# Macaron transformer block: half-step FFN, gated position-biased attention, half-step FFN

A Trainium2 kernel in raw Bass, and a series of changes to it. Each change is traced through the code, then its result is given.

The kernel runs a loop over the batch on five engine blocks, and each batch goes through `ffn_a`, attention and `ffn_b`, each behind a layer norm. The matrix products built by `product` use fp16 high and low parts accumulated in PSUM, and six 512-column slices cover `3 * HD`, so with `D` at 64 there are 16 heads. Attention first computes a row maximum per head with row 64 of `q1` at zero, then the sync engine writes the negated maximum into that row, the scores are exponentiated, and a `zrow` DMA clears the row again. The sync engine also loads `x_in`, copies the rows of `q1`, `k1`, `q2` and `k2`, and stores `x_out`. Ordering between engines is by hand-written counting semaphores whose thresholds in the batch loops grow with the batch index, and on the vector engine `link` waits for an instruction's own completion.

## The inputs

The reference program's inputs, by name, type and shape:

~~~text
L0_attn_x: float32 [8, 512, 128]
L0_attn_Wq: float32 [128, 1024]
L0_attn_Wk: float32 [128, 1024]
L0_attn_Wv: float32 [128, 1024]
L0_attn_Wproj: float32 [1024, 128]
L0_attn_q_rms_w: float32 [64]
L0_attn_k_rms_w: float32 [64]
L0_attn_omega: float32 [16]
L0_attn_u: float32 [16, 64]
L0_ffn_W1: float32 [512, 128]
L0_ffn_b1: float32 [512]
L0_ffn_W2: float32 [128, 512]
L0_ffn_b2: float32 [128]
L0_ffn_scale: float32 []
~~~

## The kernel

This version passes the check below.

~~~python
import math
from contextlib import ExitStack
import concourse.bass as bass
from concourse import mybir
ALU = mybir.AluOpType
ACT = mybir.ActivationFunctionType
AX = mybir.AxisListType
F32 = mybir.dt.float32
F16 = mybir.dt.float16
P = 128
LN_EPS = 1e-5
RMS_EPS = 1e-5
U_EPS = 1e-6
W_UP = 64.0
QKV_UP = 16.0
MASKED = -60000.0
def slopes_of(heads):
    start = 2.0 ** (-2.0 ** (-(math.log2(heads) - 3)))
    return [start * start ** i for i in range(heads)]
def macaron(nc: bass.Bass, x, Wq, Wk, Wv, Wproj, q_rms_w, k_rms_w, omega, u, W1, b1, W2, b2, scale, out):
    B, T, C = x.shape
    H, D = u.shape
    HD = H * D
    F = W1.shape[0]
    TB = T // P
    FB = F // P
    NP = H // 2
    RPT = 128 // FB
    assert C == P and T == 512 and F == 512 and D == 64 and TB == 4 and FB == 4
    REGION = {0: (0, 512), 1: (512, 384), 3: (896, 128), 2: (1024, 256)}
    SCOLS = 1280
    with ExitStack() as ctx:
        def sb(name, shape, dt=F32):
            return ctx.enter_context(nc.sbuf_tensor(name, shape, dt))
        def sem(name):
            return ctx.enter_context(nc.semaphore(name))
        ps = ctx.enter_context(nc.psum_tensor("ps", [P, 8, 512], F32))
        ps_flat = ps[:, :, :].rearrange("p a n -> p (a n)")
        ident = sb("ident", [P, P])
        ident16 = sb("ident16", [P, P], F16)
        causal16 = sb("causal16", [P, P], F16)
        causal_t16 = sb("causal_t16", [P, P], F16)
        ones = sb("ones", [P, D])
        neghalf = sb("neghalf", [P, 32])
        half = sb("half", [P, H])
        sel = sb("sel", [P, 4, P])
        jcol = sb("jcol", [P, TB])
        icol = sb("icol", [P, T])
        icol16 = sb("icol16", [P, T], F16)
        zrow = sb("zrow", [H, T], F16)
        w1s = sb("w1s", [P, F])
        w2s = sb("w2s", [P, F])
        wqkv_h = sb("wqkv_h", [P, 3 * HD], F16)
        wqkv_l = sb("wqkv_l", [P, 3 * HD], F16)
        wp_h = sb("wp_h", [P, NP, C], F16)
        wp_l = sb("wp_l", [P, NP, C], F16)
        wu = sb("wu", [P, H])
        wu_h = sb("wu_h", [P, H], F16)
        wu_l = sb("wu_l", [P, H], F16)
        b1c = sb("b1c", [P, FB])
        b2c = sb("b2c", [P, 1])
        b2half = sb("b2half", [P, 1])
        sc = sb("sc", [P, 1])
        sc_up = sb("sc_up", [P, 1])
        qw = sb("qw", [P, 1])
        kw = sb("kw", [P, 1])
        qws = sb("qws", [P, 1])
        kws = sb("kws", [P, 1])
        om = sb("om", [P, H])
        om_e = sb("om_e", [P, H])
        om_n = sb("om_n", [P, H])
        slopes = sb("slopes", [P, H])
        un = sb("un", [P, H])
        kwb = sb("kwb", [P, D])
        x_in = sb("x_in", [P, TB, C])
        x_1 = sb("x_1", [P, TB, C])
        x_2 = sb("x_2", [P, TB, C])
        x_out = sb("x_out", [P, TB, C])
        stats = sb("stats", [P, TB, 6])
        mv = sb("mv", [P, TB, 2])
        veps = sb("veps", [P, TB])
        rstd = sb("rstd", [P, TB])
        z = sb("z", [P, TB, C])
        zt_h = sb("zt_h", [P, T], F16)
        zt_l = sb("zt_l", [P, T], F16)
        od = sb("od", [P, 2, P])
        ev = sb("ev", [P, 2, F])
        w1e = sb("w1e", [P, F])
        w2e = sb("w2e", [P, F])
        w1_h = sb("w1_h", [P, F], F16)
        w1_l = sb("w1_l", [P, F], F16)
        w2_h = sb("w2_h", [P, F], F16)
        w2_l = sb("w2_l", [P, F], F16)
        hid_h = sb("hid_h", [P, FB, T], F16)
        hid_l = sb("hid_l", [P, FB, T], F16)
        o_sb = sb("o_sb", [P, T])
        sq = sb("sq", [P, 4, 512])
        ss = sb("ss", [P, TB, 32])
        ssv = sb("ssv", [P, TB, 32])
        rs = sb("rs", [P, TB, 32])
        qkn = sb("qkn", [P, 2, TB, HD])
        v = sb("v", [P, TB, HD])
        q1 = sb("q1", [P, H, T], F16)
        k1 = sb("k1", [P, H, T], F16)
        q2 = sb("q2", [P, H, T], F16)
        k2 = sb("k2", [P, H, T], F16)
        lg = sb("lg", [P, TB, H])
        lgn = sb("lgn", [P, TB, H])
        lga = sb("lga", [P, TB, H])
        lge = sb("lge", [P, TB, H])
        lgl = sb("lgl", [P, TB, H])
        sp_ = sb("sp_", [P, TB, H])
        gate = sb("gate", [P, TB, H])
        jgate = sb("jgate", [P, TB, H])
        gt = sb("gt", [P, TB, 8, H], F16)
        gtt = sb("gtt", [4 * H, T], F16)
        negm = sb("negm", [P, TB, H], F16)
        nmt = sb("nmt", [H, T], F16)
        pt = qkn[:, :, :, :].rearrange("p a t n -> p (a t n)")[:, 0:4 * SCOLS].rearrange("p (a b n) -> p a b n", a=2, b=2)
        vst = sb("vst", [P, 2, TB, 2 * D])
        rden = sb("rden", [P, T])
        yf = sb("yf", [P, T])
        y_h = sq[:, :, :].rearrange("p a n -> p (a n)").bitcast(F16).rearrange("p (a n) -> p a n", a=NP)
        y_l = sb("y_l", [P, NP, T], F16)
        wld = qkn[:, :, :, :].rearrange("p a t n -> p (a t n)")[:, 0:3 * HD]
        ub = qkn[:, :, :, :].rearrange("p a t n -> p (a t n)")[:, 3 * HD:4 * HD]
        uq = qkn[:, :, :, :].rearrange("p a t n -> p (a t n)")[:, 4 * HD:5 * HD]
        wup = qkn[:, :, :, :].rearrange("p a t n -> p (a t n)")[:, 5 * HD:8 * HD]
        wpl = v[:, 0, :].rearrange("p (a n) -> p a n", a=NP)
        wpu = v[:, 1, :].rearrange("p (a n) -> p a n", a=NP)
        w1ld = v[:, 2, 0:F].rearrange("p (a n) -> p a n", a=FB)
        w2ld = v[:, 2, F:2 * F]
        hid = qkn[:, 0, 0:2, :].rearrange("p a n -> p (a n)").rearrange("p (r n) -> p r n", n=T)
        s_wload = sem("s_wload")
        s_const = sem("s_const")
        s_unit = sem("s_unit")
        s_icol = sem("s_icol")
        s_w12_ps = sem("s_w12_ps")
        s_setup = sem("s_setup")
        s_usq = sem("s_usq")
        s_unorm = sem("s_unorm")
        s_omn = sem("s_omn")
        s_oml = sem("s_oml")
        dve_step = sem("dve_step")
        s_rows = sem("s_rows")
        s_x = sem("s_x")
        s_out = sem("s_out")
        LN = ["ffn_a", "att", "ffn_b"]
        s_var = {n: sem(f"s_var_{n}") for n in LN}
        s_rstd = {n: sem(f"s_rstd_{n}") for n in LN}
        s_z = {n: sem(f"s_z_{n}") for n in LN}
        s_zt_ps = {n: sem(f"s_zt_ps_{n}") for n in LN}
        s_zt_h = {n: sem(f"s_zt_h_{n}") for n in LN}
        s_zt_l = {n: sem(f"s_zt_l_{n}") for n in LN}
        s_o_ps = {n: sem(f"s_o_ps_{n}") for n in LN}
        s_o_sb = {n: sem(f"s_o_sb_{n}") for n in LN}
        s_ot_ps = {n: sem(f"s_ot_ps_{n}") for n in LN}
        s_x_new = {n: sem(f"s_x_new_{n}") for n in LN}
        FFN = ["ffn_a", "ffn_b"]
        s_sel_ps = {n: sem(f"s_sel_ps_{n}") for n in FFN}
        s_ev = {n: sem(f"s_ev_{n}") for n in FFN}
        s_m_ps = {n: sem(f"s_m_ps_{n}") for n in FFN}
        s_weff = {n: sem(f"s_weff_{n}") for n in FFN}
        s_wsplit = {n: sem(f"s_wsplit_{n}") for n in FFN}
        s_h_ps = {n: sem(f"s_h_ps_{n}") for n in FFN}
        s_hid = {n: sem(f"s_hid_{n}") for n in FFN}
        s_hid_h = {n: sem(f"s_hid_h_{n}") for n in FFN}
        s_hid_l = {n: sem(f"s_hid_l_{n}") for n in FFN}
        s_qkv_ps = sem("s_qkv_ps")
        s_gl_ps = sem("s_gl_ps")
        s_sq = sem("s_sq")
        s_sqsum = sem("s_sqsum")
        s_ssv = sem("s_ssv")
        s_rs = sem("s_rs")
        s_qkn = sem("s_qkn")
        s_v = sem("s_v")
        s_t_ps = sem("s_t_ps")
        s_hi = sem("s_hi")
        s_lo = sem("s_lo")
        s_dup = sem("s_dup")
        s_lg = sem("s_lg")
        s_lga = sem("s_lga")
        s_lge = sem("s_lge")
        s_lgl = sem("s_lgl")
        s_gt = sem("s_gt")
        s_gt_ps = sem("s_gt_ps")
        s_gtt = sem("s_gtt")
        s_grow = sem("s_grow")
        s_a_ps = sem("s_a_ps")
        s_a_free = sem("s_a_free")
        s_nm_ps = sem("s_nm_ps")
        s_nmt = sem("s_nmt")
        s_mrow = sem("s_mrow")
        s_zero = sem("s_zero")
        s_s_ps = sem("s_s_ps")
        s_exp = sem("s_exp")
        s_vst = sem("s_vst")
        s_pv = sem("s_pv")
        s_rden = sem("s_rden")
        s_y = sem("s_y")
        s_y_h = sem("s_y_h")
        s_y_l = sem("s_y_l")
        block = ctx.enter_context(nc.Block())
        NLOADS = 14
        def row_of(a):
            return a.rearrange("(o n) -> o n", o=1)
        @block.sync
        def _(sp):
            for i, w in enumerate((Wq, Wk, Wv)):
                sp.dma_start(wld[:, i * HD:(i + 1) * HD], w).then_inc(s_wload, 16)
            sp.dma_start(wpl, Wproj.rearrange("(a p) n -> p a n", p=P)).then_inc(s_wload, 16)
            sp.dma_start(w1ld, W1.rearrange("(a p) n -> p a n", p=P)).then_inc(s_wload, 16)
            sp.dma_start(w2ld, W2).then_inc(s_wload, 16)
            sp.dma_start(b1c[:, :], b1.rearrange("(a p) -> p a", p=P), allow_slow_non_contiguous=True).then_inc(s_wload, 16)
            sp.dma_start(b2c[:, :], b2.rearrange("(p o) -> p o", o=1)).then_inc(s_wload, 16)
            sp.dma_start(sc[:, :], row_of(scale).broadcast_to([P, 1])).then_inc(s_wload, 16)
            sp.dma_start(om[:, :], row_of(omega).broadcast_to([P, H])).then_inc(s_wload, 16)
            sp.dma_start(kwb[:, :], row_of(k_rms_w).broadcast_to([P, D])).then_inc(s_wload, 16)
            sp.dma_start(ub, row_of(u.rearrange("h d -> (h d)")).broadcast_to([P, HD])).then_inc(s_wload, 16)
            for half_ in range(2):
                sp.dma_start(qw[half_ * D:(half_ + 1) * D, :],
                             q_rms_w.rearrange("(p o) -> p o", o=1)).then_inc(s_unit, 16)
                sp.dma_start(kw[half_ * D:(half_ + 1) * D, :],
                             k_rms_w.rearrange("(p o) -> p o", o=1)).then_inc(s_unit, 16)
            sp.wait_ge(s_icol, 3)
            for h in range(H):
                sp.dma_start(q1[96:98, h, :], icol16[0:2, :]).then_inc(s_rows, 16)
            with sp.Fori(0, B) as b:
                sp.wait_ge(s_x_new["ffn_a"], b)
                sp.dma_start(x_in[:, :, :], x[b].rearrange("(t p) c -> p t c", p=P)).then_inc(s_x, 16)
                sp.wait_ge(s_hi, (b + 1) * 2 * H)
                sp.dma_start(q2[0:D, :, :], q1[0:D, :, :]).then_inc(s_dup, 16)
                sp.dma_start(k2[D:2 * D, :, :], k1[0:D, :, :]).then_inc(s_dup, 16)
                sp.wait_ge(s_gtt, b + 1)
                for r in range(4):
                    sp.dma_start(k1[96 + r:97 + r, :, :], gtt[r * H:(r + 1) * H, :]).then_inc(s_grow, 16)
                sp.wait_ge(s_nmt, b + 1)
                sp.dma_start(q1[64:65, :, :], nmt[:, :]).then_inc(s_mrow, 16)
                sp.wait_ge(s_pv, 2 + (b + 1) * NP)
                sp.dma_start(q1[64:65, :, :], zrow[:, :]).then_inc(s_zero, 16)
                sp.wait_ge(s_x_new["ffn_b"], b + 1)
                sp.dma_start(out[b].rearrange("(t p) c -> p t c", p=P), x_out[:, :, :]).then_inc(s_out, 16)
            sp.wait_ge(s_out, 16 * B)
            sp.wait_ge(s_zero, 16 * B)
        @block.gpsimd
        def _(pool):
            g = nc.gpsimd
            g.memset(ident[:, :], 0.0).then_inc(s_const, 1)
            g.memset(ident16[:, :], 0.0).then_inc(s_const, 1)
            g.memset(causal16[:, :], 0.0).then_inc(s_const, 1)
            g.memset(causal_t16[:, :], 0.0).then_inc(s_const, 1)
            g.memset(sel[:, :, :], 0.0).then_inc(s_const, 1)
            g.iota(jcol[:, :], [[P, TB]], base=-(T // 2), channel_multiplier=1,
                   allow_small_or_imprecise_dtypes=True).then_inc(s_const, 1)
            g.iota(icol[:, :], [[-1, T]], base=T // 2, channel_multiplier=0,
                   allow_small_or_imprecise_dtypes=True).then_inc(s_icol, 1)
            for t, n in ((ones, 1.0), (neghalf, -0.5), (half, 0.5)):
                g.memset(t[:, :], n).then_inc(s_const, 1)
            g.memset(zrow[:, :], 0.0).then_inc(s_const, 1)
            for h, s in enumerate(slopes_of(H)):
                last = g.memset(slopes[:, h:h + 1], s)
            last.then_inc(s_const, 1)
            pool.wait_ge(s_const, 5)
            for m in (ident, ident16):
                g.affine_select(out=m[:, :], in_=m[:, :], compare_op=ALU.not_equal, fill=1.0, base=0,
                                pattern=[[-1, P]], channel_multiplier=1).then_inc(s_const, 1)
            g.affine_select(out=causal16[:, :], in_=causal16[:, :], compare_op=ALU.is_ge, fill=MASKED, base=0,
                            pattern=[[-1, P]], channel_multiplier=1).then_inc(s_const, 1)
            g.affine_select(out=causal_t16[:, :], in_=causal_t16[:, :], compare_op=ALU.is_ge, fill=MASKED, base=0,
                            pattern=[[1, P]], channel_multiplier=-1).then_inc(s_const, 1)
            for n, first in enumerate((2, 10, 1, 9)):
                s = sel[:, n, :].rearrange("p (r e) -> p r e", r=FB)
                g.affine_select(out=s, in_=s, compare_op=ALU.not_equal, fill=1.0, base=-first,
                                pattern=[[-2, FB], [1000, RPT]], channel_multiplier=1).then_inc(s_const, 1)
            pool.wait_ge(s_const, 19)
            pool.wait_ge(s_usq, 1)
            g.tensor_tensor(un[:, :], om_n[:, :], half[:, :], ALU.pow).then_inc(s_unorm, 1)
            with pool.Fori(0, B) as b:
                def inverse_root(name):
                    pool.wait_ge(s_var[name], b + 1)
                    g.tensor_tensor(rstd[:, :], veps[:, :], neghalf[:, 0:TB], ALU.pow).then_inc(s_rstd[name], 1)
                inverse_root("ffn_a")
                inverse_root("att")
                for t in range(TB):
                    pool.wait_ge(s_ssv, b * TB + t + 1)
                    g.tensor_tensor(rs[:, t, :], ssv[:, t, :], neghalf[:, :], ALU.pow).then_inc(s_rs, 1)
                with pool.Fori(0, NP // 2) as it:
                    pool.wait_ge(s_v, (b + 1) * 2 * TB)
                    for par in range(2):
                        n = b * NP + it * 2 + par
                        pool.wait_ge(s_pv, n + 1)
                        g.tensor_copy(vst[:, par, :, :],
                                      v[:, :, bass.ds((it * 2 + par) * 2 * D, 2 * D)]).then_inc(s_vst, 1)
                inverse_root("ffn_b")
        @block.scalar
        def _(act):
            a = nc.scalar
            act.wait_ge(s_omn, 1)
            a.activation(om_e[:, :], om_n[:, :], ACT.Exp).then_inc(s_oml, 1)
            act.wait_ge(s_oml, 1)
            a.activation(om_n[:, :], om_e[:, :], ACT.Ln, bias=1.0).then_inc(s_oml, 1)
            with act.Fori(0, B) as b:
                def split_z(name):
                    act.wait_ge(s_zt_ps[name], b + 1)
                    a.activation(zt_h[:, :], ps[:, 0, :], ACT.Copy).then_inc(s_zt_h[name], 1)
                def ffn(name):
                    split_z(name)
                    for r in range(FB):
                        act.wait_ge(s_h_ps[name], b * FB + r + 1)
                        a.activation(hid[:, r, :], ps[:, 4 + r, :], ACT.Gelu, bias=b1c[:, r:r + 1],
                                     scale=1.0 / W_UP).then_inc(s_hid[name], 1)
                    act.wait_ge(s_o_ps[name], b + 1)
                    a.activation(o_sb[:, :], ps[:, 0, :], ACT.Identity, bias=b2half[:, :],
                                 scale=0.5 / W_UP).then_inc(s_o_sb[name], 1)
                def attention():
                    split_z("att")
                    for t in range(TB):
                        for c in range(6):
                            act.wait_ge(s_qkv_ps, (b * TB + t) * 6 + c + 1)
                            if c < 4:
                                act.wait_ge(s_sqsum, (b * TB + t) * 4)
                                a.activation(sq[:, c, :], ps[:, 1 + c, :], ACT.Square).then_inc(s_sq, 1)
                            else:
                                a.activation(v[:, t, (c - 4) * 512:(c - 3) * 512], ps[:, 1 + c, :],
                                             ACT.Copy).then_inc(s_v, 1)
                    act.wait_ge(s_lga, b + 1)
                    a.activation(lge[:, :, :], lga[:, :, :], ACT.Exp).then_inc(s_lge, 1)
                    act.wait_ge(s_lge, b + 1)
                    a.activation(lgl[:, :, :], lge[:, :, :], ACT.Ln, bias=1.0).then_inc(s_lgl, 1)
                    for n in range(2 * NP):
                        act.wait_ge(s_t_ps, b * 2 * NP + n + 1)
                        for hh in range(2):
                            r = slice(hh * D, (hh + 1) * D)
                            dst, w = ((q1, qws), (k1, kws))[n % 2]
                            a.activation(dst[0:D, 2 * (n // 2) + hh, :], ps[r, 1 + n % 4, :], ACT.Identity,
                                         scale=w[r, :]).then_inc(s_hi, 1)
                    with act.Fori(0, NP // 2) as it:
                        for par in range(2):
                            n = b * NP + it * 2 + par
                            act.wait_ge(s_pv, n + 1)
                            for hh in range(2):
                                act.wait_ge(s_s_ps, n * 2 + hh + 1)
                                a.activation(pt[:, par, hh, :], ps_flat[:, hh * 1536:hh * 1536 + SCOLS],
                                             ACT.Exp).then_inc(s_exp, 1)
                    act.wait_ge(s_o_ps["att"], b + 1)
                    a.activation(o_sb[:, :], ps[:, 0, :], ACT.Identity,
                                 scale=1.0 / (W_UP * QKV_UP)).then_inc(s_o_sb["att"], 1)
                ffn("ffn_a")
                attention()
                ffn("ffn_b")
        @block.tensor
        def _(pe):
            pe.wait_ge(s_const, 19)
            pe.wait_ge(s_wload, 16 * 12)
            for r in range(FB):
                pe.transpose(ps[:, 0, r * P:(r + 1) * P], w1ld[:, r, :], ident[:, :]).then_inc(s_w12_ps, 1)
            for r in range(FB):
                pe.transpose(ps[:, 1, r * P:(r + 1) * P], w2ld[:, r * P:(r + 1) * P], ident[:, :]).then_inc(s_w12_ps, 1)
            pe.wait_ge(s_setup, 1)
            pe.wait_ge(s_rows, 16 * H)
            with pe.Fori(0, B) as b:
                def product(dst, ah, al, bh, bl, first=True, last=True):
                    pe.matmul(dst, ah, bh, start=first, stop=False)
                    pe.matmul(dst, ah, bl, start=False, stop=False)
                    return pe.matmul(dst, al, bh, start=False, stop=last)
                def turn(name):
                    pe.wait_ge(s_z[name], (b + 1) * TB)
                    for t in range(TB):
                        mm = pe.transpose(ps[:, 0, t * P:(t + 1) * P], z[:, t, :], ident[:, :])
                    mm.then_inc(s_zt_ps[name], 1)
                def turn_back(name):
                    pe.wait_ge(s_o_sb[name], b + 1)
                    for t in range(TB):
                        mm = pe.transpose(ps[:, 1, t * P:(t + 1) * P], o_sb[:, t * P:(t + 1) * P], ident[:, :])
                    mm.then_inc(s_ot_ps[name], 1)
                def ffn(name):
                    turn(name)
                    for n in range(4):
                        mm = pe.matmul(ps[:, 1, n * P:(n + 1) * P], sel[:, n, :], z[:, 0, :], start=True, stop=True)
                    mm.then_inc(s_sel_ps[name], 1)
                    pe.wait_ge(s_ev[name], b + 1)
                    for n in range(2):
                        mm = pe.matmul(ps[:, 2 + n, :], od[:, n, :], ev[:, n, :], start=True, stop=True)
                    mm.then_inc(s_m_ps[name], 1)
                    pe.wait_ge(s_wsplit[name], b + 1)
                    pe.wait_ge(s_zt_l[name], b + 1)
                    for r in range(FB):
                        c = slice(r * P, (r + 1) * P)
                        product(ps[:, 4 + r, :], w1_h[:, c], w1_l[:, c], zt_h[:, :],
                                zt_l[:, :]).then_inc(s_h_ps[name], 1)
                    for r in range(FB):
                        pe.wait_ge(s_hid_l[name], b * FB + r + 1)
                        c = slice(r * P, (r + 1) * P)
                        mm = product(ps[:, 0, :], w2_h[:, c], w2_l[:, c], hid_h[:, r, :], hid_l[:, r, :],
                                     r == 0, r == FB - 1)
                    mm.then_inc(s_o_ps[name], 1)
                    turn_back(name)
                def attention():
                    turn("att")
                    pe.wait_ge(s_zt_l["att"], b + 1)
                    for t in range(TB):
                        c = slice(t * P, (t + 1) * P)
                        product(ps[:, 7, t * H:(t + 1) * H], zt_h[:, c], zt_l[:, c], wu_h[:, :],
                                wu_l[:, :]).then_inc(s_gl_ps, 1)
                        for n in range(6):
                            if t:
                                if n < 4:
                                    pe.wait_ge(s_qkn, (b * TB + t - 1) * 4 + n + 1)
                                else:
                                    pe.wait_ge(s_v, (b * TB + t - 1) * 2 + n - 3)
                            w = slice(n * 512, (n + 1) * 512)
                            product(ps[:, 1 + n, :], zt_h[:, c], zt_l[:, c], wqkv_h[:, w],
                                    wqkv_l[:, w]).then_inc(s_qkv_ps, 1)
                    pe.wait_ge(s_gt, b + 1)
                    pe.wait_ge(s_v, (b + 1) * 2 * TB)
                    for t in range(TB):
                        mm = pe.transpose(ps[:, 5, :].bitcast(F16)[:, t * P:(t + 1) * P],
                                          gt[:, t, :, :].rearrange("p r h -> p (r h)"), ident16[:, :])
                    mm.then_inc(s_gt_ps, 1)
                    pe.wait_ge(s_qkn, (b + 1) * TB * 4)
                    for n in range(2 * NP):
                        if n >= 4:
                            pe.wait_ge(s_lo, b * 2 * H + 2 * (n - 3))
                        for t in range(TB):
                            mm = pe.transpose(ps[:, 1 + n % 4, t * P:(t + 1) * P],
                                              qkn[:, n % 2, t, (n // 2) * P:(n // 2 + 1) * P], ident[:, :])
                        mm.then_inc(s_t_ps, 1)
                    with pe.Fori(0, H // 2) as it:
                        pe.wait_ge(s_lo, (b + 1) * 2 * H)
                        pe.wait_ge(s_grow, 64 * (b + 1))
                        pe.wait_ge(s_zero, 16 * b)
                        for par in range(2):
                            h = it * 2 + par
                            for ib in range(TB):
                                pe.wait_ge(s_a_free, (b * H + h) * TB + ib + 1)
                                keys = (ib + 1) * P
                                dst = ps[:, par * 4 + ib, :]
                                pe.matmul(dst[:, 0:keys], q1[:, bass.ds(h, 1), ib * P:keys].rearrange("p a n -> p (a n)"),
                                          k1[:, bass.ds(h, 1), 0:keys].rearrange("p a n -> p (a n)"), start=True, stop=False)
                                pe.matmul(dst[:, ib * P:keys], ident16[:, :], causal16[:, :], start=False,
                                          stop=True).then_inc(s_a_ps, 1)
                    pe.wait_ge(s_a_free, 2 * TB + (b + 1) * H * TB)
                    for t in range(TB):
                        mm = pe.transpose(ps[0:H, 0, :].bitcast(F16)[:, t * P:(t + 1) * P], negm[:, t, :], ident16[:, :])
                    mm.then_inc(s_nm_ps, 1)
                    def scores(p, n):
                        pe.wait_ge(s_mrow, 16 * (b + 1))
                        pe.wait_ge(s_dup, 32 * (b + 1))
                        pe.wait_ge(s_exp, n * 2)
                        for hh in range(2):
                            h = p * 2 + hh
                            for kb, (col, width) in REGION.items():
                                dst = ps_flat[:, hh * 1536 + col:hh * 1536 + col + width]
                                def part(t, a, z):
                                    return t[:, bass.ds(h, 1), a:z].rearrange("p a n -> p (a n)")
                                pe.matmul(dst, part(k1, kb * P, kb * P + P), part(q1, kb * P, T), start=True, stop=False)
                                pe.matmul(dst, part(k2, kb * P, kb * P + P), part(q2, kb * P, T), start=False, stop=False)
                                mm = pe.matmul(dst[:, 0:P], ident16[:, :], causal_t16[:, :], start=False, stop=True)
                            mm.then_inc(s_s_ps, 1)
                    def weighted(par, n):
                        pe.wait_ge(s_exp, n * 2 + 2)
                        pe.wait_ge(s_vst, n + 1)
                        pe.wait_ge(s_y, n)
                        for bank in (6, 7):
                            for kb in range(TB):
                                col, width = REGION[kb]
                                for hh in range(2):
                                    r = slice(hh * D, (hh + 1) * D)
                                    mm = pe.matmul(ps[r, bank, kb * P:T], vst[:, par, kb, r] if bank == 6 else ones[:, :],
                                                   pt[:, par, hh, col:col + width], start=kb == 0, stop=kb == TB - 1)
                        mm.then_inc(s_pv, 1)
                    with pe.Fori(0, NP // 2) as it:
                        n = b * NP + it * 2
                        scores(it * 2, n)
                        scores(it * 2 + 1, n + 1)
                        weighted(0, n)
                        weighted(1, n + 1)
                    pe.wait_ge(s_y_l, (b + 1) * NP)
                    for p in range(NP):
                        mm = product(ps[:, 0, :], wp_h[:, p, :], wp_l[:, p, :], y_h[:, p, :], y_l[:, p, :],
                                     p == 0, p == NP - 1)
                    mm.then_inc(s_o_ps["att"], 1)
                    turn_back("att")
                ffn("ffn_a")
                attention()
                ffn("ffn_b")
        @block.vector
        def _(dve):
            d = nc.vector
            steps = [0]
            def link(ins):
                steps[0] += 1
                ins.then_inc(dve_step, 1)
                dve.wait_ge(dve_step, steps[0])
            d.memset(q1[64:128, :, :], 0.0).then_inc(s_a_free, 2 * TB)
            d.memset(k1[64:128, :, :], 0.0).then_inc(s_pv, 2)
            dve.wait_ge(s_a_free, 2 * TB)
            dve.wait_ge(s_pv, 2)
            link(d.memset(q1[96:100, :, :], 1.0))
            d.memset(k1[64:65, :, :], 1.0).then_inc(s_icol, 1)
            dve.wait_ge(s_icol, 2)
            d.tensor_copy(icol16[:, :], icol[:, :]).then_inc(s_icol, 1)
            dve.wait_ge(s_wload, 16 * 12)
            dve.wait_ge(s_unit, 64)
            link(d.tensor_scalar(wup, wld, QKV_UP, None, ALU.mult))
            link(d.tensor_copy(wqkv_h[:, :], wup))
            d.tensor_tensor(wqkv_l[:, :], wup, wqkv_h[:, :], ALU.subtract)
            link(d.tensor_scalar(wpu, wpl, W_UP, None, ALU.mult))
            link(d.tensor_copy(wp_h[:, :, :], wpu))
            d.tensor_tensor(wp_l[:, :, :], wpu, wp_h[:, :, :], ALU.subtract)
            d.tensor_scalar(b2half[:, :], b2c[:, :], 0.5, None, ALU.mult)
            d.tensor_scalar(sc_up[:, :], sc[:, :], W_UP, None, ALU.mult)
            d.tensor_scalar(qws[:, :], qw[:, :], 1.0 / (math.sqrt(D) * QKV_UP), None, ALU.mult)
            d.tensor_scalar(kws[:, :], kw[:, :], 1.0 / QKV_UP, None, ALU.mult)
            u3 = ub.rearrange("p (h n) -> p h n", h=H)
            q3 = uq.rearrange("p (h n) -> p h n", h=H)
            k3 = wld[:, HD:2 * HD].rearrange("p (h n) -> p h n", h=H)
            link(d.tensor_tensor(q3, u3, u3, ALU.mult))
            d.tensor_reduce(om_n[:, :], q3, AX.X, ALU.add).then_inc(s_usq, 1)
            dve.wait_ge(s_unorm, 1)
            link(d.tensor_scalar(un[:, :], un[:, :], U_EPS, None, ALU.max))
            link(d.reciprocal(un[:, :], un[:, :]))
            link(d.tensor_tensor(q3, u3, un[:, :].unsqueeze(2).broadcast_to([P, H, D]), ALU.mult))
            link(d.tensor_tensor(q3, q3, kwb[:, :].unsqueeze(1).broadcast_to([P, H, D]), ALU.mult))
            link(d.tensor_tensor(q3, q3, k3, ALU.mult))
            link(d.tensor_reduce(wu[:, :], q3, AX.X, ALU.add))
            link(d.tensor_scalar(wu[:, :], wu[:, :], W_UP / math.sqrt(D), None, ALU.mult))
            link(d.tensor_copy(wu_h[:, :], wu[:, :]))
            d.tensor_tensor(wu_l[:, :], wu[:, :], wu_h[:, :], ALU.subtract)
            link(d.tensor_scalar(om_e[:, :], om[:, :], -1.0, None, ALU.mult))
            d.tensor_tensor(om_n[:, :], om[:, :], om_e[:, :], ALU.min).then_inc(s_omn, 1)
            dve.wait_ge(s_oml, 2)
            link(d.scalar_tensor_tensor(om[:, :], om[:, :], 0.0, om_n[:, :], ALU.max, ALU.add))
            dve.wait_ge(s_const, 19)
            link(d.tensor_tensor(om[:, :], om[:, :], slopes[:, :], ALU.mult))
            dve.wait_ge(s_w12_ps, 2 * FB)
            d.tensor_scalar(w1s[:, :], ps[:, 0, :], W_UP, None, ALU.mult)
            link(d.tensor_scalar(w2s[:, :], ps[:, 1, :], W_UP, None, ALU.mult))
            link(d.memset(gt[:, :, :, :], 0.0))
            d.memset(ev[:, :, :], 0.0).then_inc(s_setup, 1)
            dve.wait_ge(s_setup, 1)
            before = steps[0]
            with dve.Fori(0, B) as b:
                in_batch = [0]
                def link(ins):
                    in_batch[0] += 1
                    ins.then_inc(dve_step, 1)
                    dve.wait_ge(dve_step, b * LINKS + before + in_batch[0])
                LINKS = 24
                def norm(name, src):
                    for t in range(TB):
                        ins = d.bn_stats(stats[:, t, :], src[:, t, :])
                    link(ins)
                    d.memset(veps[:, :], LN_EPS)
                    for t in range(TB):
                        ins = d.bn_aggr(mv[:, t, :], stats[:, t, :])
                    link(ins)
                    d.tensor_tensor(veps[:, :], mv[:, :, 1], veps[:, :], ALU.add).then_inc(s_var[name], 1)
                    dve.wait_ge(s_rstd[name], b + 1)
                    for t in range(TB):
                        d.tensor_scalar(z[:, t, :], src[:, t, :], mv[:, t, 0:1], rstd[:, t:t + 1], ALU.subtract,
                                        ALU.mult).then_inc(s_z[name], 1)
                    dve.wait_ge(s_zt_h[name], b + 1)
                    d.tensor_tensor(zt_l[:, :], ps[:, 0, :], zt_h[:, :], ALU.subtract).then_inc(s_zt_l[name], 1)
                def add_back(name, src, dst):
                    dve.wait_ge(s_ot_ps[name], b + 1)
                    d.tensor_tensor(dst[:, :, :].rearrange("p t c -> p (t c)"), ps[:, 1, :],
                                    src[:, :, :].rearrange("p t c -> p (t c)"), ALU.add).then_inc(s_x_new[name], 1)
                    dve.wait_ge(s_x_new[name], b + 1)
                def ffn(name, src, dst):
                    norm(name, src)
                    dve.wait_ge(s_sel_ps[name], b + 1)
                    for n in range(2):
                        d.tensor_copy(od[:, n, :], ps[:, 1, n * P:(n + 1) * P])
                    for r in range(FB):
                        rows = slice(r * RPT, (r + 1) * RPT)
                        d.tensor_copy(ev[rows, 0, r * P:(r + 1) * P], ps[rows, 1, 2 * P:3 * P])
                        dst2 = ev[rows, 1, :].rearrange("p (k r q) -> p k r q", k=FB, r=FB)[:, :, r, :]
                        ins = d.tensor_copy(dst2, ps[rows, 1, 3 * P:4 * P].rearrange("p (q k) -> p k q", k=FB))
                    ins.then_inc(s_ev[name], 1)
                    dve.wait_ge(s_m_ps[name], b + 1)
                    d.scalar_tensor_tensor(w1e[:, :], ps[:, 2, :], sc_up[:, :], w1s[:, :], ALU.mult, ALU.add)
                    link(d.scalar_tensor_tensor(w2e[:, :], ps[:, 3, :], sc_up[:, :], w2s[:, :], ALU.mult, ALU.add))
                    d.tensor_copy(w1_h[:, :], w1e[:, :])
                    link(d.tensor_copy(w2_h[:, :], w2e[:, :]))
                    d.tensor_tensor(w1_l[:, :], w1e[:, :], w1_h[:, :], ALU.subtract)
                    d.tensor_tensor(w2_l[:, :], w2e[:, :], w2_h[:, :], ALU.subtract).then_inc(s_wsplit[name], 1)
                    for r in range(FB):
                        dve.wait_ge(s_hid[name], b * FB + r + 1)
                        link(d.tensor_copy(hid_h[:, r, :], hid[:, r, :]))
                        d.tensor_tensor(hid_l[:, r, :], hid[:, r, :], hid_h[:, r, :],
                                        ALU.subtract).then_inc(s_hid_l[name], 1)
                    if name == "ffn_b":
                        dve.wait_ge(s_out, 16 * b)
                    add_back(name, src, dst)
                def attention():
                    norm("att", x_1)
                    for t in range(TB):
                        for c in range(4):
                            dve.wait_ge(s_sq, (b * TB + t) * 4 + c + 1)
                            d.tensor_reduce(ss[:, t, c * 8:(c + 1) * 8],
                                            sq[:, c, :].rearrange("p (h n) -> p h n", n=D), AX.X,
                                            ALU.add).then_inc(s_sqsum, 1)
                        dve.wait_ge(s_sqsum, (b * TB + t + 1) * 4)
                        d.tensor_scalar(ssv[:, t, :], ss[:, t, :], 1.0 / (D * QKV_UP * QKV_UP), RMS_EPS, ALU.mult,
                                        ALU.add).then_inc(s_ssv, 1)
                        dve.wait_ge(s_rs, b * TB + t + 1)
                        for c in range(4):
                            d.tensor_tensor(qkn[:, c // 2, t, (c % 2) * 512:(c % 2 + 1) * 512].rearrange("p (h n) -> p h n", n=D),
                                            ps[:, 1 + c, :].rearrange("p (h n) -> p h n", n=D),
                                            rs[:, t, c * 8:(c + 1) * 8].unsqueeze(2).broadcast_to([P, 8, D]),
                                            ALU.mult).then_inc(s_qkn, 1)
                    dve.wait_ge(s_gl_ps, (b + 1) * TB)
                    link(d.scalar_tensor_tensor(lg[:, :, :], ps[:, 7, 0:TB * H].rearrange("p (t h) -> p t h", h=H),
                                                1.0 / W_UP, rs[:, :, H:2 * H], ALU.mult, ALU.mult))
                    link(d.tensor_scalar(lgn[:, :, :], lg[:, :, :], -1.0, None, ALU.mult))
                    d.tensor_tensor(lga[:, :, :], lg[:, :, :], lgn[:, :, :], ALU.min).then_inc(s_lga, 1)
                    dve.wait_ge(s_lgl, b + 1)
                    link(d.scalar_tensor_tensor(sp_[:, :, :], lg[:, :, :], 0.0, lgl[:, :, :], ALU.max, ALU.add))
                    link(d.tensor_tensor(gate[:, :, :], sp_[:, :, :], om[:, :].unsqueeze(1).broadcast_to([P, TB, H]),
                                         ALU.mult))
                    link(d.tensor_tensor(jgate[:, :, :], gate[:, :, :],
                                         jcol[:, :].unsqueeze(2).broadcast_to([P, TB, H]), ALU.mult))
                    d.tensor_copy(gt[:, :, 0, :], gate[:, :, :])
                    link(d.tensor_copy(gt[:, :, 2, :], jgate[:, :, :]))
                    d.tensor_tensor(gt[:, :, 1, :], gate[:, :, :], gt[:, :, 0, :], ALU.subtract)
                    d.tensor_tensor(gt[:, :, 3, :], jgate[:, :, :], gt[:, :, 2, :], ALU.subtract).then_inc(s_gt, 1)
                    dve.wait_ge(s_gt_ps, b + 1)
                    d.tensor_copy(gtt[:, :], ps[0:4 * H, 5, :].bitcast(F16)[:, 0:T]).then_inc(s_gtt, 1)
                    for n in range(2 * NP):
                        for hh in range(2):
                            r = slice(hh * D, (hh + 1) * D)
                            h = 2 * (n // 2) + hh
                            dst, hi, w = ((q2[D:2 * D, h, :], q1, qws), (k2[0:D, h, :], k1, kws))[n % 2]
                            dve.wait_ge(s_hi, (b * 2 * NP + n) * 2 + hh + 1)
                            d.scalar_tensor_tensor(dst, ps[r, 1 + n % 4, :], w[r, :], hi[0:D, h, :], ALU.mult,
                                                   ALU.subtract).then_inc(s_lo, 1)
                    with dve.Fori(0, H // 2) as it:
                        for par in range(2):
                            h = it * 2 + par
                            for ib in range(TB):
                                dve.wait_ge(s_a_ps, (b * H + h) * TB + ib + 1)
                                d.tensor_reduce(negm[:, ib, bass.ds(h, 1)], ps[:, par * 4 + ib, 0:(ib + 1) * P], AX.X,
                                                ALU.max, negate=True).then_inc(s_a_free, 1)
                    dve.wait_ge(s_nm_ps, b + 1)
                    d.tensor_copy(nmt[:, :], ps[0:H, 0, :].bitcast(F16)[:, 0:T]).then_inc(s_nmt, 1)
                    with dve.Fori(0, NP) as p:
                        n = b * NP + p
                        dve.wait_ge(s_pv, n + 3)
                        d.reciprocal(rden[:, :], ps[:, 7, :]).then_inc(s_rden, 1)
                        dve.wait_ge(s_rden, n + 1)
                        d.tensor_tensor(yf[:, :], ps[:, 6, :], rden[:, :], ALU.mult).then_inc(s_y, 1)
                        dve.wait_ge(s_y, n + 1)
                        yh = y_h[:, bass.ds(p, 1), :].rearrange("p a n -> p (a n)")
                        yl = y_l[:, bass.ds(p, 1), :].rearrange("p a n -> p (a n)")
                        d.tensor_copy(yh, yf[:, :]).then_inc(s_y_h, 1)
                        dve.wait_ge(s_y_h, n + 1)
                        d.tensor_tensor(yl, yf[:, :], yh, ALU.subtract).then_inc(s_y_l, 1)
                    add_back("att", x_1, x_2)
                dve.wait_ge(s_x, 16 * (b + 1))
                ffn("ffn_a", x_in, x_1)
                attention()
                ffn("ffn_b", x_2, x_out)
                assert in_batch[0] == LINKS, in_batch
_INS = ["L0_attn_x", "L0_attn_Wq", "L0_attn_Wk", "L0_attn_Wv", "L0_attn_Wproj", "L0_attn_q_rms_w", "L0_attn_k_rms_w",
        "L0_attn_omega", "L0_attn_u", "L0_ffn_W1", "L0_ffn_b1", "L0_ffn_W2", "L0_ffn_b2", "L0_ffn_scale"]
def kernel(**inputs):
    import numpy as np
    import concourse.bacc as bacc
    from concourse.bass_utils import run_bass_kernel_spmd
    nc = bacc.Bacc("TRN2", target_bir_lowering=False, num_devices=1)
    arrays, args = {}, []
    for name in _INS:
        a = np.ascontiguousarray(inputs[name])
        a = a.reshape(a.shape or (1,))
        arrays[f"in_{name}"] = a
        args.append(nc.dram_tensor(f"in_{name}", a.shape, mybir.dt.from_np(a.dtype), kind="ExternalInput").ap())
    shape = arrays["in_L0_attn_x"].shape
    args.append(nc.dram_tensor("out_0", shape, F32, kind="ExternalOutput").ap())
    macaron(nc, *args)
    r = run_bass_kernel_spmd(nc, [arrays], core_ids=[0])
    return r.results[0]["out_0"]
~~~

## The check

Each version is built for the chip and then run in the instruction-level simulator with its race detector on. The run must end, and the outputs must be finite and agree with the reference within bounds. A version can fail by a data race (a PSUM bank conflict among them), a semaphore race, a deadlock, NaN or inf, wrong values, a read of memory that it has not written, or a refusal by the build. The simulator fills memory that was never written with NaN and refuses most reads of bytes that still belong to an earlier tile.

## Change 1, to the kernel above

~~~diff
--- before.py
+++ after.py
@@ -225,8 +225,10 @@
             sp.wait_ge(s_icol, 3)
             for h in range(H):
                 sp.dma_start(q1[96:98, h, :], icol16[0:2, :]).then_inc(s_rows, 16)
+            sp.wait_ge(s_const, 19)
+            sp.dma_start(q1[64:65, :, :], zrow[:, :]).then_inc(s_zero, 16)
             with sp.Fori(0, B) as b:
-                sp.wait_ge(s_x_new["ffn_a"], b)
+                sp.wait_ge(s_x_new["ffn_a"], b + 1)
                 sp.dma_start(x_in[:, :, :], x[b].rearrange("(t p) c -> p t c", p=P)).then_inc(s_x, 16)
                 sp.wait_ge(s_hi, (b + 1) * 2 * H)
                 sp.dma_start(q2[0:D, :, :], q1[0:D, :, :]).then_inc(s_dup, 16)
@@ -240,8 +242,8 @@
                 sp.dma_start(q1[64:65, :, :], zrow[:, :]).then_inc(s_zero, 16)
                 sp.wait_ge(s_x_new["ffn_b"], b + 1)
                 sp.dma_start(out[b].rearrange("(t p) c -> p t c", p=P), x_out[:, :, :]).then_inc(s_out, 16)
-            sp.wait_ge(s_out, 16 * B)
-            sp.wait_ge(s_zero, 16 * B)
+            sp.wait_ge(s_out, 16 * (B + 1))
+            sp.wait_ge(s_zero, 16 * (B + 1))
         @block.gpsimd
         def _(pool):
             g = nc.gpsimd
@@ -318,7 +320,7 @@
                         for c in range(6):
                             act.wait_ge(s_qkv_ps, (b * TB + t) * 6 + c + 1)
                             if c < 4:
-                                act.wait_ge(s_sqsum, (b * TB + t) * 4)
+                                act.wait_ge(s_sqsum, (b * TB + t) * 4 + 4)
                                 a.activation(sq[:, c, :], ps[:, 1 + c, :], ACT.Square).then_inc(s_sq, 1)
                             else:
                                 a.activation(v[:, t, (c - 4) * 512:(c - 3) * 512], ps[:, 1 + c, :],
@@ -446,7 +448,7 @@
                     def scores(p, n):
                         pe.wait_ge(s_mrow, 16 * (b + 1))
                         pe.wait_ge(s_dup, 32 * (b + 1))
-                        pe.wait_ge(s_exp, n * 2)
+                        pe.wait_ge(s_exp, n * 2 + 1)
                         for hh in range(2):
                             h = p * 2 + hh
                             for kb, (col, width) in REGION.items():
@@ -458,9 +460,9 @@
                                 mm = pe.matmul(dst[:, 0:P], ident16[:, :], causal_t16[:, :], start=False, stop=True)
                             mm.then_inc(s_s_ps, 1)
                     def weighted(par, n):
-                        pe.wait_ge(s_exp, n * 2 + 2)
+                        pe.wait_ge(s_exp, n * 2 + 3)
                         pe.wait_ge(s_vst, n + 1)
-                        pe.wait_ge(s_y, n)
+                        pe.wait_ge(s_y, n + 1)
                         for bank in (6, 7):
                             for kb in range(TB):
                                 col, width = REGION[kb]
@@ -496,6 +498,11 @@
             d.memset(k1[64:128, :, :], 0.0).then_inc(s_pv, 2)
             dve.wait_ge(s_a_free, 2 * TB)
             dve.wait_ge(s_pv, 2)
+            d.memset(stats[:, :, :], 0.0).then_inc(s_sqsum, 4)
+            d.memset(mv[:, :, :], 0.0).then_inc(s_y, 1)
+            d.memset(ssv[:, :, :], 0.0).then_inc(s_exp, 1)
+            d.memset(veps[:, :], 0.0).then_inc(s_x_new["ffn_a"], 1)
+            d.memset(x_out[:, :, :], 0.0).then_inc(s_out, 16)
             link(d.memset(q1[96:100, :, :], 1.0))
             d.memset(k1[64:65, :, :], 1.0).then_inc(s_icol, 1)
             dve.wait_ge(s_icol, 2)
@@ -566,7 +573,7 @@
                     dve.wait_ge(s_ot_ps[name], b + 1)
                     d.tensor_tensor(dst[:, :, :].rearrange("p t c -> p (t c)"), ps[:, 1, :],
                                     src[:, :, :].rearrange("p t c -> p (t c)"), ALU.add).then_inc(s_x_new[name], 1)
-                    dve.wait_ge(s_x_new[name], b + 1)
+                    dve.wait_ge(s_x_new[name], b + (2 if name == "ffn_a" else 1))
                 def ffn(name, src, dst):
                     norm(name, src)
                     dve.wait_ge(s_sel_ps[name], b + 1)
@@ -591,7 +598,7 @@
                         d.tensor_tensor(hid_l[:, r, :], hid[:, r, :], hid_h[:, r, :],
                                         ALU.subtract).then_inc(s_hid_l[name], 1)
                     if name == "ffn_b":
-                        dve.wait_ge(s_out, 16 * b)
+                        dve.wait_ge(s_out, 16 * (b + 1))
                     add_back(name, src, dst)
                 def attention():
                     norm("att", x_1)
@@ -601,7 +608,7 @@
                             d.tensor_reduce(ss[:, t, c * 8:(c + 1) * 8],
                                             sq[:, c, :].rearrange("p (h n) -> p h n", n=D), AX.X,
                                             ALU.add).then_inc(s_sqsum, 1)
-                        dve.wait_ge(s_sqsum, (b * TB + t + 1) * 4)
+                        dve.wait_ge(s_sqsum, (b * TB + t + 2) * 4)
                         d.tensor_scalar(ssv[:, t, :], ss[:, t, :], 1.0 / (D * QKV_UP * QKV_UP), RMS_EPS, ALU.mult,
                                         ALU.add).then_inc(s_ssv, 1)
                         dve.wait_ge(s_rs, b * TB + t + 1)
@@ -650,7 +657,7 @@
                         d.reciprocal(rden[:, :], ps[:, 7, :]).then_inc(s_rden, 1)
                         dve.wait_ge(s_rden, n + 1)
                         d.tensor_tensor(yf[:, :], ps[:, 6, :], rden[:, :], ALU.mult).then_inc(s_y, 1)
-                        dve.wait_ge(s_y, n + 1)
+                        dve.wait_ge(s_y, n + 2)
                         yh = y_h[:, bass.ds(p, 1), :].rearrange("p a n -> p (a n)")
                         yl = y_l[:, bass.ds(p, 1), :].rearrange("p a n -> p (a n)")
                         d.tensor_copy(yh, yf[:, :]).then_inc(s_y_h, 1)
~~~

The change raises `s_zero`, `s_sqsum`, `s_y`, `s_exp`, `s_x_new["ffn_a"]` and `s_out` once before the batch loops, through a `zrow` DMA and five memsets, and raises many of their waits to match. Two things are to be checked: whether every wait on the five memset-raised semaphores counts the early increment, and whether the tensor block's `s_zero` wait orders its `q1` reads after the latest `zrow` DMA.

The memsets add 4 to `s_sqsum`, 1 each to `s_y`, `s_exp` and `s_x_new["ffn_a"]`, and 16 to `s_out`; each has two waits. With g = b * TB + t, `s_sqsum` stands at 4 + 4g before block g and 4(g + 2) after it, the counts now asked. Around pair n, `s_y` goes from n + 1 to n + 2 and `s_exp` from 2n + 1 to 2n + 3. `s_x_new["ffn_a"]` is awaited at b + 1 and b + 2, `s_out` at 16(b + 1) and 16(B + 1). All ten waits count the early increment.

The DMAs issued before batch b bring `s_zero` to 16(b + 1), so `pe.wait_ge(s_zero, 16 * b)` can pass with the latest `zrow` outstanding. `pe.wait_ge(s_grow, 64 * (b + 1))` above it needs every increment of four `k1` DMAs issued later on that queue. Both kinds move 16 rows, so use 16 DMA engines. The Trainium skill's "DMA: Bandwidth & Descriptors" says an engine's semaphore write lands only after its earlier writes. `q1` row 64 is therefore settled.

Verdict: it passes the check.

Result: the version passed the check.

## Change 2, on top of change 1

~~~diff
--- before.py
+++ after.py
@@ -430,7 +430,7 @@
                     with pe.Fori(0, H // 2) as it:
                         pe.wait_ge(s_lo, (b + 1) * 2 * H)
                         pe.wait_ge(s_grow, 64 * (b + 1))
-                        pe.wait_ge(s_zero, 16 * b)
+                        pe.wait_ge(s_zero, 16 * (b + 1))
                         for par in range(2):
                             h = it * 2 + par
                             for ib in range(TB):
~~~

The change raises the tensor block's wait on `s_zero`, ahead of the matmuls that read `q1` and `k1`, from `16 * b` to `16 * (b + 1)`. Two things are to be checked: whether that count is reached in every batch without needing the same batch's closing `zrow` DMA, and whether it implies that every earlier `zrow` write to `q1[64:65]` has landed.

Two lines raise `s_zero`, each by 16: the `zrow` DMA ahead of `with sp.Fori(0, B) as b`, and the one late in each batch. Before batch b the first has been issued once and the second b times, 16(b + 1) in all. The first stands only behind `sp.wait_ge(s_icol, 3)` and `sp.wait_ge(s_const, 19)`, raised by gpsimd and vector setup code, so batch 0 gets its 16 from it alone. Batch b's closing DMA stands behind `sp.wait_ge(s_pv, 2 + (b + 1) * NP)`, which needs `weighted` matmuls issued after this wait. The count is reached without it.

Because that closing DMA cannot be issued until the wait has passed, only the b + 1 earlier DMAs can supply the count. Each must have posted all 16, with none to spare, and a full 16 means the data has landed. Row 64 is then zero for the matmuls in all eight trips of `it`. The next write to it, from `nmt`, waits on `s_nmt`, raised after those matmuls.

Verdict: it passes the check.

Result: the version passed the check.

## Change 3, to the kernel above

~~~diff
--- before.py
+++ after.py
@@ -225,8 +225,10 @@
             sp.wait_ge(s_icol, 3)
             for h in range(H):
                 sp.dma_start(q1[96:98, h, :], icol16[0:2, :]).then_inc(s_rows, 16)
+            sp.wait_ge(s_const, 19)
+            sp.dma_start(q1[64:65, :, :], zrow[:, :]).then_inc(s_zero, 16)
             with sp.Fori(0, B) as b:
-                sp.wait_ge(s_x_new["ffn_a"], b)
+                sp.wait_ge(s_x_new["ffn_a"], b + 1)
                 sp.dma_start(x_in[:, :, :], x[b].rearrange("(t p) c -> p t c", p=P)).then_inc(s_x, 16)
                 sp.wait_ge(s_hi, (b + 1) * 2 * H)
                 sp.dma_start(q2[0:D, :, :], q1[0:D, :, :]).then_inc(s_dup, 16)
~~~

The change adds a `zrow` DMA into `q1[64:65]` that raises `s_zero` before the sync engine's batch loop, and raises that loop's wait on `s_x_new["ffn_a"]` from `b` to `b + 1`. Two things are to be checked: whether the added DMA is ordered before the tensor block's reads of `q1`, and whether `s_x_new["ffn_a"]` can reach `b + 1` before batch `b` of `x_in` is loaded.

In batch 0 `pe.wait_ge(s_zero, 16 * b)` asks for 0, but `pe.wait_ge(s_grow, 64 * (b + 1))` asks for 64 from four DMAs issued after the added one on the same queue. Each moves 16 rows and uses 16 DMA engines. The Trainium skill's "DMA: Bandwidth & Descriptors" says an engine's semaphore write lands only after its earlier writes, so the tensor block's reads of `q1` would follow the added DMA.

`s_x_new["ffn_a"]` starts at 0, and its only increment is the `tensor_tensor` of `add_back` in `ffn_a`, once per batch. In batch 0 the sync block waits for it to reach 1 before it issues the `x_in` load. That load is the only line that raises `s_x`. The vector block opens batch 0 with `dve.wait_ge(s_x, 16 * (b + 1))`, asking for 16 with 0 posted, and `add_back` lies behind that wait. Sync waits for vector and vector for sync, and the other blocks starve behind `norm`. The closing `sp.wait_ge(s_zero, 16 * B)`, now one DMA short of the total, is never reached.

Verdict: it deadlocks.

Result: the version deadlocked.

~~~text
DeadlockException: Deadlock detected!
simulate(): machine quiescent with 44 timeline(s) still parked — deadlock:
  core 0 I-1529: parked on SemWait { wait: SyncWait { sync_type: semaphore, id: 112, ant_name: Some("s_x"), wait_mode: sem_ge_reg, wait_value: None, wait_reg: Some("DVE_tmp_1526") }, receive_overhead_ns: 7 }
  core 0 I-1530: parked on DeviceAcquire { device: Engine { engine: DVE, component: WAIT_STAGE }, role: OTHER, parts: DeviceParts { mask: 65535, mode: 0 } }
  core 0 I-1531: parked on DeviceAcquire { device: Engine { engine: DVE, component: WAIT_STAGE }, role: OTHER, parts: DeviceParts { mask: 65535, mode: 0 } }
  core 0 I-1532: parked on DeviceAcquire { device: Engine { engine: DVE, component: WAIT_STAGE }, role: OTHER, parts: DeviceParts { mask: 65535, mode: 0 } }
[cut]
~~~

## Change 4, on top of change 2

~~~diff
--- before.py
+++ after.py
@@ -598,7 +598,7 @@
                         d.tensor_tensor(hid_l[:, r, :], hid[:, r, :], hid_h[:, r, :],
                                         ALU.subtract).then_inc(s_hid_l[name], 1)
                     if name == "ffn_b":
-                        dve.wait_ge(s_out, 16 * (b + 1))
+                        dve.wait_ge(s_out, 16 * b)
                     add_back(name, src, dst)
                 def attention():
                     norm("att", x_1)
~~~

The change lowers the vector block's wait on `s_out`, ahead of `add_back` in `ffn_b`, from `16 * (b + 1)` to `16 * b`. Two things are to be checked: whether the previous batch's output DMA has finished reading `x_out` before `add_back` writes it, and whether the first batch's write to `x_out` is ordered after the setup memset of that buffer.

With the setup memset's 16, `s_out` stands at 16(b + 1) once the b earlier output DMAs are done, so `dve.wait_ge(s_out, 16 * b)` can pass with batch b - 1's DMA outstanding. The vector block opens batch b with `dve.wait_ge(s_x, 16 * (b + 1))`, which needs all 16 increments of that batch's `x_in` load. The sync block issues this load after batch b - 1's output DMA, on the same queue, and both have 128 partitions outermost, so both use all 16 engines. The Trainium skill's "DMA: Bandwidth & Descriptors" says that when a later descriptor of an engine's queue completes, an earlier one has finished reading. Every read of `x_out` is over before batch b's `ffn_a` begins.

In batch 0 the wait asks for 0. The memset of `x_out` is followed on the vector queue by `link(d.memset(q1[96:100, :, :], 1.0))`, and `link` waits for that instruction to complete. The queue is strict FIFO, so the `x_out` memset has finished long before `add_back`. `sp.wait_ge(s_out, 16 * (B + 1))` still collects every increment.

Verdict: it passes the check.

Result: the version passed the check.

## Change 5, on top of change 2

~~~diff
--- before.py
+++ after.py
@@ -320,7 +320,7 @@
                         for c in range(6):
                             act.wait_ge(s_qkv_ps, (b * TB + t) * 6 + c + 1)
                             if c < 4:
-                                act.wait_ge(s_sqsum, (b * TB + t) * 4 + 4)
+                                act.wait_ge(s_sqsum, (b * TB + t) * 4)
                                 a.activation(sq[:, c, :], ps[:, 1 + c, :], ACT.Square).then_inc(s_sq, 1)
                             else:
                                 a.activation(v[:, t, (c - 4) * 512:(c - 3) * 512], ps[:, 1 + c, :],
~~~

The change lowers the scalar block's wait on `s_sqsum`, ahead of each `Square` into `sq`, from `(b * TB + t) * 4 + 4` to `(b * TB + t) * 4`. Two things are to be checked: whether block `t - 1`'s reductions of `sq` are complete before block `t` overwrites it, and whether at `t == 0` the previous batch's uses of `sq` and its alias `y_h` are complete.

Let g = b * TB + t. Four setup increments are in `s_sqsum`, so a count of 4g covers reductions only through block g - 2. Each `Square` also stands behind `act.wait_ge(s_qkv_ps, (b * TB + t) * 6 + c + 1)`. For t of 1 to 3 the tensor block computes that slice after `pe.wait_ge(s_qkn, (b * TB + t - 1) * 4 + n + 1)`. The vector block raises `s_qkn` for block g - 1 after its wait for 4(g + 1) on `s_sqsum`, which is 4 early plus 4g real increments. All four reductions of block g - 1 are therefore complete before `sq` is overwritten.

At t == 0 the tensor block skips the `s_qkn` wait. The scalar block left batch b - 1's attention through `act.wait_ge(s_o_ps["att"], b + 1)`, raised by the last matmul reading `y_h`; matmuls complete in program order. Those matmuls follow `pe.wait_ge(s_y_l, (b + 1) * NP)`, raised by the vector instruction that reads `yh`, and the vector block had already waited for that batch's reductions. In batch 0 `sq` has no earlier user.

Verdict: it passes the check.

Result: the version passed the check.
